# A change to a kernel

A Trainium2 kernel in raw Bass. Each change is traced through the code before it is run; then its result is given, and at the end why.

## The inputs

From the reference program:

~~~python
kernel_name = 'mk_xattn_seq_d4_seqx_r8_913f70'
~~~

The reference program's inputs, by name, type and shape:

~~~text
x: float32 [4, 512, 128]
ctx_2048: float32 [4, 77, 256]
mask_S_fk1: float32 [512]
mask_S_fk0: float32 [512]
L0_xattn_Wq: float32 [128, 1024]
L0_xattn_Wk: float32 [256, 1024]
L0_xattn_Wv: float32 [256, 1024]
L0_xattn_Wo: float32 [1024, 128]
L0_xattn_bo: float32 [128]
L0_xattn_token_indices_A: int32 [2]
L0_xattn_token_indices_B: int32 [2]
L1_xattn_wq: float32 [128, 128]
L1_xattn_wk: float32 [256, 32]
L1_xattn_wv: float32 [256, 32]
L1_xattn_wo: float32 [128, 128]
L1_xattn_norm_w: float32 [128]
L2_xattn_Wq: float32 [128, 1024]
L2_xattn_Wk: float32 [256, 1024]
L2_xattn_Wv: float32 [256, 1024]
L2_xattn_Wo: float32 [1024, 128]
L2_xattn_bo: float32 [128]
L2_xattn_token_indices_A: int32 [2]
L2_xattn_token_indices_B: int32 [2]
L3_xattn_Wq: float32 [128, 1024]
L3_xattn_Wk: float32 [256, 1024]
L3_xattn_Wv: float32 [256, 1024]
L3_xattn_Wo: float32 [1024, 128]
L3_xattn_bo: float32 [128]
L3_xattn_token_indices_A: int32 [2]
L3_xattn_token_indices_B: int32 [2]
~~~

## The kernel

This version passes the check below.

~~~python
from contextlib import ExitStack
import concourse.bass as bass
from concourse import mybir
F32 = mybir.dt.float32
F32R = mybir.dt.float32r
I32 = mybir.dt.int32
ALU = mybir.AluOpType
ACT = mybir.ActivationFunctionType
AX = mybir.AxisListType
LAYERS = 4
BATCH, SEQ, C = 4, 512, 128
KEYS, CTX = 77, 256
HEADS, HDIM = 16, 64
INNER = HEADS * HDIM
P = 128
TILES = BATCH * SEQ // P
TPB = SEQ // P
HK = HEADS * KEYS
BK = BATCH * KEYS
CHUNKS = [(c * P, min(P, HK - c * P)) for c in range((HK + P - 1) // P)]
QUADS = [CHUNKS[0:4], CHUNKS[4:8], CHUNKS[8:10]]
NQ = len(QUADS)
HPB = 4
HALF = 2 * HPB
OUT_PARTS = [(0, 3), (3, 6), (6, 8), (8, 10)]
KC = CTX // P
PAIRS = INNER // P
SUPPRESS = 20.0
RING = 3
MARKED = 4
N_WDMA = 7
N_CONST = 9
NORM_W, SCALE, MEAN, EPS, BO = range(5)
TURN_BANK, OUT_BANK = 4, 7
def core_steps(tiles):
    for s in tiles:
        if s >= 8 and s % TPB == 0:
            yield "residual", s // TPB - 2
        if s + 2 < TILES:
            yield "scores", s + 2
        if s + 1 < TILES:
            yield "softmax", s + 1
        if s >= TPB:
            yield "output", s - TPB
        yield "turn", s
        if s >= 8 and s % TPB == 1:
            yield "split", s // TPB - 2
START = [("scores", 0), ("vw", 0), ("vw", 1), ("scores", 1), ("softmax", 0), ("vw", 2), ("vw", 3)]
PREP = ([("turn_w", 0), ("kv", 0), ("kv", 1)]
        + [x for c in range(PAIRS) for x in ([("kv", c + 1)] if 1 <= c < PAIRS - 1 else []) + [("m", c)]]
        + [("w", c) for c in range(PAIRS)] + [("norm", 0)])
ATTEND = START + list(core_steps(range(TILES)))
SCHEDULE = (START + list(core_steps(range(14))) + PREP[0:1] + list(core_steps([14])) + PREP[1:3]
            + list(core_steps([15])) + PREP[3:4] + [("residual", 2), ("output", 12)] + PREP[4:6]
            + [("split", 2), ("output", 13)] + PREP[6:8] + [("output", 14)] + PREP[8:10] + [("output", 15)]
            + PREP[10:12] + [("residual", 3), ("split", 3)] + PREP[12:])
LAST = (ATTEND + [("residual", 2), ("output", 12), ("output", 13), ("final", 0), ("output", 14), ("final", 1),
                  ("output", 15), ("final", 2), ("residual", 3), ("final", 3)])
def build(nc, x, ctx, wq, wk, wv, wo, small, idx, masks, ident, key, keys, before, upto, out):
    with ExitStack() as stack:
        def sb(name, shape, dt=F32):
            return stack.enter_context(nc.sbuf_tensor(name, shape, dt))
        def sem(name):
            return stack.enter_context(nc.semaphore(name))
        ps = stack.enter_context(nc.psum_tensor("ps", [P, 8, 512], F32))
        ident_sb = sb("ident_sb", [P, P])
        x_sb = sb("x_sb", [P, TILES, C])
        xsq = x_sb[:].rearrange("p (b j) c -> p b (j c)", b=BATCH)
        xT = sb("xT", [P, BATCH, SEQ])
        xT_hi = sb("xT_hi", [P, BATCH, SEQ], F32R)
        xT_lo = sb("xT_lo", [P, BATCH, SEQ], F32R)
        ones = sb("ones", [P, 1])
        halfs = sb("halfs", [P, TILES])
        msum = sb("msum", [P, TILES])
        inv = sb("inv", [P, TILES])
        small_sb = sb("small_sb", [P, LAYERS, 5])
        rowscale = sb("rowscale", [P, LAYERS])
        ctx_sb = sb("ctx_sb", [KEYS, BATCH, CTX])
        ctxT = sb("ctxT", [P, KC, BK])
        wq_sb = sb("wq_sb", [P, INNER])
        wk_sb = sb("wk_sb", [P, KC, INNER])
        wv_sb = sb("wv_sb", [P, KC, INNER])
        wo_sb = sb("wo_sb", [P, PAIRS, C])
        wqT = sb("wqT", [P, PAIRS, C])
        kT = sb("kT", [P, 2, BK])
        m_hi = sb("m_hi", [P, BATCH, HEADS, KEYS], F32R)
        m_lo = sb("m_lo", [P, BATCH, HEADS, KEYS], F32R)
        vwT = sb("vwT", [P, BATCH, HEADS, KEYS])
        vw = sb("vw", [P, BATCH, len(CHUNKS), C])
        vT = vw[:, 0:2].rearrange("p b c n -> p (b c n)")[:, 0:PAIRS * BK].rearrange("p (c n) -> p c n", n=BK)
        prob = sb("prob", [P, RING, HK])
        mx = sb("mx", [P, RING, HEADS])
        tot = sb("tot", [P, RING, HEADS])
        rec = sb("rec", [P, RING, HEADS])
        pT = sb("pT", [P, 2, len(CHUNKS), SEQ])
        mask_sb = sb("mask_sb", [P, 2, TPB])
        side_bias = sb("side_bias", [P, 2, TPB])
        in_place = sb("in_place", [P, LAYERS, 2, MARKED])
        bias_a = sb("bias_a", [P, TPB, MARKED])
        bias = sb("bias", [P, TPB, MARKED])
        key_sb = sb("key_sb", [KEYS, 2])
        idx_sb = sb("idx_sb", [KEYS, LAYERS, 4], I32)
        idx_f = sb("idx_f", [KEYS, LAYERS, 4])
        hit = sb("hit", [KEYS, 2, LAYERS, 4])
        in_b = sb("in_b", [KEYS, LAYERS])
        not_b = sb("not_b", [KEYS, LAYERS])
        in_a = sb("in_a", [KEYS, LAYERS])
        marked = sb("marked", [KEYS, LAYERS])
        plain = sb("plain", [KEYS, LAYERS])
        slot = sb("slot", [KEYS, 3, LAYERS])
        sides = pT[0:KEYS, 0, 0:2].rearrange("p a n -> p (a n)").rearrange("p (l s n) -> p l s n", l=LAYERS, s=2)
        keys_sb = pT[0:KEYS, 0, 2, 0:KEYS]
        before_sb = pT[0:KEYS, 0, 3, 0:KEYS]
        upto_sb = pT[0:KEYS, 0, 4, 0:KEYS]
        order = sb("order", [KEYS, LAYERS, KEYS])
        s_const = sem("s_const")
        s_x = sem("s_x")
        s_weights = sem("s_weights")
        s_stored = sem("s_stored")
        s_half = sem("s_half")
        s_setup = sem("s_setup")
        s_ready = sem("s_ready")
        s_marked = sem("s_marked")
        s_cum_mm = sem("s_cum_mm")
        s_order = sem("s_order")
        s_ind_mm = sem("s_ind_mm")
        s_ind = sem("s_ind")
        s_bias = sem("s_bias")
        s_biased = sem("s_biased")
        s_xT_mm, s_xT_act, s_xT_dve = sem("s_xT_mm"), sem("s_xT_act"), sem("s_xT_dve")
        s_xhi, s_xlo = sem("s_xhi"), sem("s_xlo")
        s_xsq = sem("s_xsq")
        s_norm_mm, s_msum, s_inv = sem("s_norm_mm"), sem("s_msum"), sem("s_inv")
        s_wqs = sem("s_wqs")
        s_wqT_mm, s_wqT_act, s_wqT_dve = sem("s_wqT_mm"), sem("s_wqT_act"), sem("s_wqT_dve")
        s_ctx_mm, s_ctx_act, s_ctx_dve = sem("s_ctx_mm"), sem("s_ctx_act"), sem("s_ctx_dve")
        s_k_mm, s_k = sem("s_k_mm"), sem("s_k")
        s_v_mm, s_v = sem("s_v_mm"), sem("s_v")
        s_m_mm, s_mhi, s_mlo = sem("s_m_mm"), sem("s_mhi"), sem("s_mlo")
        s_w_mm, s_w_act, s_w_dve = sem("s_w_mm"), sem("s_w_act"), sem("s_w_dve")
        s_vw_mm, s_vw_act, s_vw_dve = sem("s_vw_mm"), sem("s_vw_act"), sem("s_vw_dve")
        s_scores = sem("s_scores")
        s_max = sem("s_max")
        s_shift = sem("s_shift")
        s_exp, s_sum, s_rec, s_prob = sem("s_exp"), sem("s_sum"), sem("s_rec"), sem("s_prob")
        s_pT_mm, s_pT = sem("s_pT_mm"), sem("s_pT")
        s_out = sem("s_out")
        s_resid = sem("s_resid")
        s_fin_mm, s_fin = sem("s_fin_mm"), sem("s_fin")
        x_dram = x.rearrange("b (t p) c -> p (b t) c", p=P)
        out_dram = out.rearrange("b (t p) c -> p (b t) c", p=P)
        block = stack.enter_context(nc.Block())
        def by_head(ap):
            return ap.rearrange("p (h k) -> p h k", k=KEYS)
        def by_batch(bank):
            return bank[:, 0:BK].rearrange("p (b k) -> p b k", k=KEYS)
        def half_banks(h):
            return ps[:, 2 * h:2 * h + 2, 0:HPB * KEYS].rearrange("p a (h k) -> p a h k", k=KEYS)
        def walk(schedule, l, does):
            for step, n in schedule:
                if step in does:
                    does[step](l + 1 if step in ("turn_w", "kv", "m", "w", "norm") else l, n)
        def run(engine, does):
            walk(PREP, -1, does)
            with engine.Fori(0, LAYERS - 1) as l:
                walk(SCHEDULE, l, does)
            walk(LAST, LAYERS - 1, does)
        def first(l):
            return isinstance(l, int) and l == 0
        @block.sync
        def _(sp):
            for b in range(BATCH):
                sp.dma_start(x_sb[:, TPB * b:TPB * (b + 1)], x_dram[:, TPB * b:TPB * (b + 1)]).then_inc(s_x, 16)
            for l in range(LAYERS):
                if l >= 1:
                    sp.wait_ge(s_wqs, l)
                    sp.wait_ge(s_w_mm, l * HEADS)
                sp.dma_start(wq_sb[:], wq[l]).then_inc(s_weights, 16)
                wk_l = wk[l].rearrange("(k p) n -> p k n", p=P)
                wv_l = wv[l].rearrange("(k p) n -> p k n", p=P)
                sp.dma_start(wk_sb[:, 0], wk_l[:, 0]).then_inc(s_weights, 16)
                sp.dma_start(wk_sb[:, 1], wk_l[:, 1]).then_inc(s_weights, 16)
                sp.dma_start(wv_sb[:, 0], wv_l[:, 0]).then_inc(s_weights, 16)
                sp.dma_start(wv_sb[:, 1], wv_l[:, 1]).then_inc(s_weights, 16)
                wo_l = wo[l].rearrange("(c p) n -> p c n", p=P)
                sp.dma_start(wo_sb[:, 0:4], wo_l[:, 0:4]).then_inc(s_weights, 16)
                sp.dma_start(wo_sb[:, 4:8], wo_l[:, 4:8]).then_inc(s_weights, 16)
            for b in range(BATCH):
                sp.wait_ge(s_fin, b + 1)
                sp.dma_start(out_dram[:, TPB * b:TPB * (b + 1)], x_sb[:, TPB * b:TPB * (b + 1)]).then_inc(s_stored, 16)
            sp.wait_ge(s_stored, 16 * BATCH)
        @block.tensor
        def _(pe):
            pe.wait_ge(s_const, 16 * N_CONST)
            pe.wait_ge(s_x, 16 * BATCH)
            for b in range(BATCH):
                for j in range(TPB):
                    mm = nc.tensor.transpose(ps[:, b, j * P:(j + 1) * P], x_sb[:, TPB * b + j], ident_sb[:])
                mm.then_inc(s_xT_mm, 1)
            pe.wait_ge(s_marked, 1)
            nc.tensor.matmul(ps[0:KEYS, 4, 0:LAYERS], before_sb, marked[:], start=True, stop=True)
            nc.tensor.matmul(ps[0:KEYS, 4, LAYERS:2 * LAYERS], upto_sb, marked[:],
                             start=True, stop=True).then_inc(s_cum_mm, 1)
            pe.wait_ge(s_order, 1)
            for l in range(LAYERS):
                for side in range(2):
                    at = (2 * l + side) * MARKED
                    mm = nc.tensor.matmul(ps[:, 5, at:at + MARKED], sides[:, l, side], order[:, l, 0:MARKED],
                                          start=True, stop=True)
            mm.then_inc(s_ind_mm, 1)
            def turn_w(l, _):
                pe.wait_ge(s_wqs, l + 1)
                if first(l):
                    pe.wait_ge(s_xT_act, 2)
                    pe.wait_ge(s_xT_dve, 2)
                else:
                    pe.wait_ge(s_shift, l * (2 * TILES) - 1)
                for half in range(2):
                    for i in range(4):
                        c = 4 * half + i
                        mm = nc.tensor.transpose(ps[:, half, i * P:(i + 1) * P], wq_sb[:, c * P:(c + 1) * P], ident_sb[:])
                    mm.then_inc(s_wqT_mm, 1)
                if not first(l):
                    pe.wait_ge(s_shift, l * (2 * TILES))
                for kc in range(KC):
                    for b in range(BATCH):
                        mm = nc.tensor.matmul(ps[:, 2 + kc, b * KEYS:(b + 1) * KEYS], ctx_sb[:, b, kc * P:(kc + 1) * P],
                                              order[:, l], start=True, stop=True)
                    mm.then_inc(s_ctx_mm, 1)
            def kv(l, c):
                if c == 0:
                    pe.wait_ge(s_weights, (l + 1) * (16 * N_WDMA))
                    pe.wait_ge(s_ctx_act, l + 1)
                    pe.wait_ge(s_ctx_dve, l + 1)
                    pe.wait_ge(s_wqT_act, l + 1)
                    pe.wait_ge(s_wqT_dve, l + 1)
                else:
                    pe.wait_ge(s_k, l * PAIRS + c)
                for kc in range(KC):
                    mm = nc.tensor.matmul(ps[:, 0, 0:BK], wk_sb[:, kc, c * P:(c + 1) * P], ctxT[:, kc],
                                          start=(kc == 0), stop=(kc == KC - 1))
                mm.then_inc(s_k_mm, 1)
                if c >= 1:
                    pe.wait_ge(s_v, l * PAIRS + c)
                for kc in range(KC):
                    mm = nc.tensor.matmul(ps[:, 1, 0:BK], wv_sb[:, kc, c * P:(c + 1) * P], ctxT[:, kc],
                                          start=(kc == 0), stop=(kc == KC - 1))
                mm.then_inc(s_v_mm, 1)
            def m(l, c):
                pe.wait_ge(s_k, l * PAIRS + (c + 1))
                for h in (2 * c, 2 * c + 1):
                    r = HDIM * (h % 2)
                    if h >= 2:
                        pe.wait_ge(s_mlo, l * HEADS + (h - 1))
                    nc.tensor.matmul(ps[:, 2 + h % 2, 0:BK], wqT[r:r + HDIM, c], kT[r:r + HDIM, c % 2],
                                     start=True, stop=True).then_inc(s_m_mm, 1)
            def w(l, c):
                if c == 0:
                    pe.wait_ge(s_v, l * PAIRS + PAIRS)
                for h in (2 * c, 2 * c + 1):
                    r = HDIM * (h % 2)
                    if h >= 2:
                        pe.wait_ge(s_w_act if h % 2 else s_w_dve, l * PAIRS + c)
                    if first(l) and h < 2:
                        pe.wait_ge(s_ind, 1)
                    nc.tensor.matmul(ps[:, 4 + h % 2, 0:BK], wo_sb[r:r + HDIM, c], vT[r:r + HDIM, c],
                                     start=True, stop=True).then_inc(s_w_mm, 1)
            def norm(l, _):
                pe.wait_ge(s_xsq, (l + 1) * BATCH)
                for t in range(TILES):
                    mm = nc.tensor.matmul(ps[:, OUT_BANK, t:t + 1], xsq[:, t // TPB, (t % TPB) * P:(t % TPB + 1) * P],
                                          ones[:], start=True, stop=True)
                mm.then_inc(s_norm_mm, 1)
            def vw_turn(l, b):
                if b == 0:
                    pe.wait_ge(s_w_act, l * PAIRS + PAIRS)
                    pe.wait_ge(s_w_dve, l * PAIRS + PAIRS)
                flat = vwT[:, b].rearrange("p h k -> p (h k)")
                for q, quad in enumerate(QUADS):
                    f = NQ * b + q
                    if f >= 3:
                        pe.wait_ge(s_vw_act if f % 2 else s_vw_dve, l * 6 + (f - 1) // 2)
                    for i, (at, n) in enumerate(quad):
                        mm = nc.tensor.transpose(ps[0:n, TURN_BANK + f % 3, i * P:(i + 1) * P], flat[:, at:at + n],
                                                 ident_sb[:])
                    mm.then_inc(s_vw_mm, 1)
            def scores(l, t):
                b, j = t // TPB, t % TPB
                if t == 0:
                    pe.wait_ge(s_mlo, l * HEADS + HEADS)
                    pe.wait_ge(s_v, l * PAIRS + PAIRS)
                if j == 0:
                    pe.wait_ge(s_xlo, l * BATCH + (b + 1))
                hi, lo = xT_hi[:, b, j * P:(j + 1) * P], xT_lo[:, b, j * P:(j + 1) * P]
                for half in range(2):
                    if t >= 1:
                        pe.wait_ge(s_shift, l * (2 * TILES) + (2 * t + half - 1))
                    for i in range(2):
                        n, h0 = 2 * half + i, HALF * half + HPB * i
                        bank = ps[:, n, 0:HPB * KEYS]
                        cols_hi = m_hi[:, b, h0:h0 + HPB].rearrange("p h k -> p (h k)")
                        cols_lo = m_lo[:, b, h0:h0 + HPB].rearrange("p h k -> p (h k)")
                        nc.tensor.matmul(bank, hi, cols_hi, start=True, stop=False)
                        nc.tensor.matmul(bank, hi, cols_lo, start=False, stop=False)
                        mm = nc.tensor.matmul(bank, lo, cols_hi, start=False, stop=True)
                    mm.then_inc(s_scores, 1)
            def turn(l, t):
                pe.wait_ge(s_prob, l * TILES + (t + 1))
                if t == 0:
                    pe.wait_ge(s_vw_act, l * 6 + 6)
                    pe.wait_ge(s_vw_dve, l * 6 + 6)
                for q, quad in enumerate(QUADS):
                    n = NQ * t + q
                    if t >= 1:
                        pe.wait_ge(s_pT, l * (NQ * TILES) + (n - 2))
                    for i, (at, rows) in enumerate(quad):
                        mm = nc.tensor.transpose(ps[0:rows, TURN_BANK + q, i * P:(i + 1) * P],
                                                 prob[:, t % RING, at:at + rows], ident_sb[:])
                    mm.then_inc(s_pT_mm, 1)
            def output(l, part):
                b = part // TPB
                if part % TPB == 0:
                    pe.wait_ge(s_pT, l * (NQ * TILES) + NQ * TPB * (b + 1))
                    if b == 0:
                        pe.wait_ge(s_msum, l + 1)
                    else:
                        pe.wait_ge(s_resid, l * BATCH + b)
                for c in range(*OUT_PARTS[part % TPB]):
                    rows = CHUNKS[c][1]
                    mm = nc.tensor.matmul(ps[:, OUT_BANK], vw[0:rows, b, c], pT[0:rows, b % 2, c],
                                          start=(c == 0), stop=(c == len(CHUNKS) - 1))
                if part % TPB == TPB - 1:
                    mm.then_inc(s_out, 1)
            def final(l, b):
                pe.wait_ge(s_resid, LAYERS * BATCH - BATCH + b + 1)
                pe.wait_ge(s_shift, LAYERS * 2 * TILES)
                for j in range(TPB):
                    mm = nc.tensor.transpose(ps[:, b, j * P:(j + 1) * P], xT[:, b, j * P:(j + 1) * P], ident_sb[:])
                mm.then_inc(s_fin_mm, 1)
            run(pe, {"turn_w": turn_w, "kv": kv, "m": m, "w": w, "norm": norm, "vw": vw_turn,
                     "scores": scores, "turn": turn, "output": output, "final": final})
        @block.scalar
        def _(act):
            for dst, src in ((idx_sb[:], idx), (key_sb[:], key), (keys_sb, keys), (ident_sb[:], ident),
                             (small_sb[:], small), (before_sb, before), (upto_sb, upto),
                             (ctx_sb[:], ctx.rearrange("b k d -> k b d")), (mask_sb[:], masks)):
                act.dma_start(dst, src).then_inc(s_const, 16)
            for b in (0, 2):
                act.wait_ge(s_xT_mm, b + 1)
                nc.scalar.copy(xT[:, b], ps[:, b]).then_inc(s_xT_act, 1)
            def split(l, b):
                act.wait_ge(s_resid, l * BATCH + (b + 1))
                nc.scalar.copy(xT_hi[:, b], xT[:, b]).then_inc(s_xhi, 1)
            for b in range(BATCH):
                act.wait_ge(s_xT_dve if b % 2 else s_xT_act, b // 2 + 1)
                nc.scalar.copy(xT_hi[:, b], xT[:, b]).then_inc(s_xhi, 1)
            def turn_w(l, _):
                act.wait_ge(s_wqT_mm, l * 2 + 1)
                nc.scalar.copy(wqT[:, 0:4].rearrange("p c n -> p (c n)"), ps[:, 0]).then_inc(s_wqT_act, 1)
                act.wait_ge(s_ctx_mm, l * 2 + 1)
                nc.scalar.copy(ctxT[:, 0], ps[:, 2, 0:BK]).then_inc(s_ctx_act, 1)
            def kv(l, c):
                act.wait_ge(s_k_mm, l * PAIRS + (c + 1))
                if c >= 2:
                    act.wait_ge(s_m_mm, l * HEADS + 2 * (c - 1))
                nc.scalar.copy(kT[:, c % 2], ps[:, 0, 0:BK]).then_inc(s_k, 1)
            def m(l, c):
                for h in (2 * c, 2 * c + 1):
                    act.wait_ge(s_m_mm, l * HEADS + (h + 1))
                    nc.scalar.copy(m_hi[:, :, h], by_batch(ps[:, 2 + h % 2])).then_inc(s_mhi, 1)
            def w(l, c):
                h = 2 * c + 1
                act.wait_ge(s_w_mm, l * HEADS + (h + 1))
                nc.scalar.copy(vwT[:, :, h], by_batch(ps[:, 5])).then_inc(s_w_act, 1)
            def keep_vw(l, b):
                for f in range(NQ * b, NQ * b + NQ):
                    if f % 2 == 0:
                        act.wait_ge(s_vw_mm, l * (NQ * BATCH) + (f + 1))
                        copy_quad(nc.scalar.copy, vw[:, b], f % NQ, ps[:, TURN_BANK + f % 3]).then_inc(s_vw_act, 1)
            def exp(l, t):
                if t == 0:
                    act.wait_ge(s_inv, l + 1)
                act.wait_ge(s_shift, l * (2 * TILES) + 2 * (t + 1))
                nc.scalar.activation(prob[:, t % RING], prob[:, t % RING], ACT.Exp, scale=inv[:, t:t + 1]
                                     ).then_inc(s_exp, 1)
            def keep_pT(l, t):
                b, j = t // TPB, t % TPB
                if j == 0 and b >= 2:
                    act.wait_ge(s_out, l * BATCH + (b - 1))
                if t == 0 and not first(l):
                    act.wait_ge(s_out, l * BATCH)
                for q in range(NQ):
                    n = NQ * t + q
                    act.wait_ge(s_pT_mm, l * (NQ * TILES) + (n + 1))
                    copy_quad(nc.scalar.copy, pT[:, b % 2, :, j * P:(j + 1) * P], q, ps[:, TURN_BANK + q]
                              ).then_inc(s_pT, 1)
            def final(l, b):
                if b % 2 == 0:
                    act.wait_ge(s_fin_mm, b + 1)
                    if b:
                        act.wait_ge(s_fin, b)
                    nc.scalar.copy(x_sb[:, TPB * b:TPB * (b + 1)].rearrange("p t c -> p (t c)"), ps[:, b]).then_inc(s_fin, 1)
            run(act, {"turn_w": turn_w, "kv": kv, "m": m, "w": w, "vw": keep_vw, "softmax": exp, "turn": keep_pT,
                      "split": split, "final": final})
        @block.vector
        def _(dve):
            done = [0]
            def chain(ins):
                done[0] += 1
                ins.then_inc(s_setup, 1)
                dve.wait_ge(s_setup, done[0])
            dve.wait_ge(s_const, 16 * N_CONST)
            chain(nc.vector.tensor_copy(idx_f[:], idx_sb[:]))
            for w in range(2):
                last = nc.vector.tensor_scalar(hit[:, w], idx_f[:], key_sb[:, w:w + 1], None, ALU.is_equal)
            chain(last)
            chain(nc.vector.tensor_tensor(hit[:, 0], hit[:, 0], hit[:, 1], ALU.max))
            nc.vector.tensor_tensor(in_b[:], hit[:, 0, :, 2], hit[:, 0, :, 3], ALU.max)
            chain(nc.vector.tensor_tensor(in_a[:], hit[:, 0, :, 0], hit[:, 0, :, 1], ALU.max))
            chain(nc.vector.tensor_scalar(not_b[:], in_b[:], -1.0, 1.0, ALU.mult, ALU.add))
            chain(nc.vector.tensor_tensor(in_a[:], in_a[:], not_b[:], ALU.mult))
            nc.vector.tensor_tensor(marked[:], in_a[:], in_b[:], ALU.add).then_inc(s_marked, 1)
            dve.wait_ge(s_marked, 1)
            chain(nc.vector.tensor_scalar(plain[:], marked[:], -1.0, 1.0, ALU.mult, ALU.add))
            nc.vector.tensor_copy(sides[:, :, 0], in_a[:].unsqueeze(2).to_broadcast([KEYS, LAYERS, P]))
            nc.vector.tensor_copy(sides[:, :, 1], in_b[:].unsqueeze(2).to_broadcast([KEYS, LAYERS, P]))
            dve.wait_ge(s_cum_mm, 1)
            nc.vector.tensor_tensor(slot[:, 0], ps[0:KEYS, 4, 0:LAYERS], marked[:], ALU.mult)
            chain(nc.vector.scalar_tensor_tensor(slot[:, 1], ps[0:KEYS, 4, LAYERS:2 * LAYERS], key_sb[:, 0:1], plain[:],
                                                 ALU.add, ALU.mult))
            chain(nc.vector.tensor_tensor(slot[:, 2], slot[:, 0], slot[:, 1], ALU.add))
            for l in range(LAYERS):
                last = nc.vector.tensor_scalar(order[:, l], keys_sb, slot[:, 2, l:l + 1], None, ALU.is_equal)
            last.then_inc(s_order, 1)
            nc.vector.tensor_tensor(rowscale[:], small_sb[:, :, NORM_W], small_sb[:, :, SCALE], ALU.mult).then_inc(s_ready, 1)
            for b in (1, 3):
                dve.wait_ge(s_xT_mm, b + 1)
                nc.vector.tensor_copy(xT[:, b], ps[:, b]).then_inc(s_xT_dve, 1)
            chain(nc.vector.tensor_scalar(side_bias[:], mask_sb[:], 1.0, SUPPRESS, ALU.subtract, ALU.mult))
            dve.wait_ge(s_ind_mm, 1)
            nc.vector.tensor_copy(in_place[:].rearrange("p l s j -> p (l s j)"), ps[:, 5, 0:LAYERS * 2 * MARKED]
                                  ).then_inc(s_ind, 1)
            dve.wait_ge(s_ind, 1)
            def token_bias(l):
                wide = [P, TPB, MARKED]
                for side, to in ((0, bias_a), (1, bias)):
                    last = nc.vector.tensor_tensor(to[:], side_bias[:, side].unsqueeze(2).to_broadcast(wide),
                                                   in_place[:, bass.ds(l, 1), side].to_broadcast(wide), ALU.mult)
                last.then_inc(s_bias, 1)
                dve.wait_ge(s_bias, l * 2 + 1)
                nc.vector.tensor_tensor(bias[:], bias[:], bias_a[:], ALU.add).then_inc(s_bias, 1)
            def scale_wq(l):
                dve.wait_ge(s_weights, (l + 1) * (16 * N_WDMA))
                nc.vector.tensor_scalar(wq_sb[:], wq_sb[:], rowscale[:, bass.ds(l, 1)], None, ALU.mult).then_inc(s_wqs, 1)
            def turn_w(l, _):
                scale_wq(l)
                dve.wait_ge(s_wqT_mm, l * 2 + 2)
                nc.vector.tensor_copy(wqT[:, 4:8].rearrange("p c n -> p (c n)"), ps[:, 1]).then_inc(s_wqT_dve, 1)
                dve.wait_ge(s_ctx_mm, l * 2 + 2)
                nc.vector.tensor_copy(ctxT[:, 1], ps[:, 3, 0:BK]).then_inc(s_ctx_dve, 1)
            def kv(l, c):
                dve.wait_ge(s_v_mm, l * PAIRS + (c + 1))
                nc.vector.tensor_copy(vT[:, c], ps[:, 1, 0:BK]).then_inc(s_v, 1)
            def m(l, c):
                for h in (2 * c, 2 * c + 1):
                    dve.wait_ge(s_mhi, l * HEADS + (h + 1))
                    nc.vector.tensor_tensor(m_lo[:, :, h], by_batch(ps[:, 2 + h % 2]), m_hi[:, :, h].bitcast(F32),
                                            ALU.subtract).then_inc(s_mlo, 1)
            def w(l, c):
                h = 2 * c
                dve.wait_ge(s_w_mm, l * HEADS + (h + 1))
                nc.vector.tensor_copy(vwT[:, :, h], by_batch(ps[:, 4])).then_inc(s_w_dve, 1)
            def norm(l, _):
                dve.wait_ge(s_norm_mm, l + 1)
                nc.vector.tensor_scalar(msum[:], ps[:, OUT_BANK, 0:TILES], small_sb[:, bass.ds(l, 1), MEAN],
                                        small_sb[:, bass.ds(l, 1), EPS], ALU.mult, ALU.add).then_inc(s_msum, 1)
                token_bias(l)
            def keep_vw(l, b):
                for f in range(NQ * b, NQ * b + NQ):
                    if f % 2:
                        dve.wait_ge(s_vw_mm, l * (NQ * BATCH) + (f + 1))
                        copy_quad(nc.vector.tensor_copy, vw[:, b], f % NQ, ps[:, TURN_BANK + f % 3]).then_inc(s_vw_dve, 1)
            def shift(l, t):
                at = l * (2 * TILES) + 2 * t
                wide = [P, 2, HPB]
                own_max = [mx[:, t % RING, HALF * half:HALF * (half + 1)].rearrange("p (a h) -> p a h", a=2)
                           for half in range(2)]
                if t == 0:
                    dve.wait_ge(s_bias, l * 2 + 2)
                for half in range(2):
                    dve.wait_ge(s_scores, at + (half + 1))
                    places = half_banks(half)[:, :, :, 0:MARKED]
                    nc.vector.tensor_tensor(places, places,
                                            bias[:, t % TPB].unsqueeze(1).unsqueeze(1).to_broadcast(wide + [MARKED]),
                                            ALU.add).then_inc(s_biased, 1)
                for half in range(2):
                    dve.wait_ge(s_biased, at + (half + 1))
                    nc.vector.tensor_reduce(own_max[half], half_banks(half), AX.X, ALU.max).then_inc(s_max, 1)
                if t >= RING:
                    dve.wait_ge(s_pT_mm, l * (NQ * TILES) + NQ * (t - RING + 1))
                for half in range(2):
                    dve.wait_ge(s_max, at + (half + 1))
                    to = prob[:, t % RING, HALF * KEYS * half:HALF * KEYS * (half + 1)]
                    nc.vector.tensor_tensor(to.rearrange("p (a h k) -> p a h k", a=2, k=KEYS), half_banks(half),
                                            own_max[half].unsqueeze(3).to_broadcast(wide + [KEYS]),
                                            ALU.subtract).then_inc(s_shift, 1)
            def denominators(l, t):
                dve.wait_ge(s_exp, l * TILES + (t + 1))
                nc.vector.tensor_reduce(tot[:, t % RING], by_head(prob[:, t % RING]), AX.X, ALU.add).then_inc(s_sum, 1)
                dve.wait_ge(s_sum, l * TILES + (t + 1))
                nc.vector.reciprocal(rec[:, t % RING], tot[:, t % RING]).then_inc(s_rec, 1)
            def residual(l, b):
                dve.wait_ge(s_out, l * BATCH + (b + 1))
                nc.vector.scalar_tensor_tensor(xT[:, b], ps[:, OUT_BANK], small_sb[:, bass.ds(l, 1), BO], xT[:, b],
                                               ALU.add, ALU.add).then_inc(s_resid, 1)
            def final(l, b):
                if b % 2:
                    dve.wait_ge(s_fin_mm, b + 1)
                    dve.wait_ge(s_fin, b)
                    nc.vector.tensor_copy(x_sb[:, TPB * b:TPB * (b + 1)].rearrange("p t c -> p (t c)"), ps[:, b]
                                          ).then_inc(s_fin, 1)
            run(dve, {"turn_w": turn_w, "kv": kv, "m": m, "w": w, "norm": norm, "vw": keep_vw, "scores": shift,
                      "softmax": denominators, "residual": residual, "final": final})
        @block.gpsimd
        def _(pool):
            nc.gpsimd.memset(ones[:], 1.0)
            nc.gpsimd.memset(halfs[:], -0.5).then_inc(s_half, 1)
            pool.wait_ge(s_half, 1)
            def halve_and_square(b):
                nc.gpsimd.tensor_tensor(xT_lo[:, b], xT[:, b], xT_hi[:, b].bitcast(F32), ALU.subtract).then_inc(s_xlo, 1)
                nc.gpsimd.tensor_tensor(xsq[:, b], xT[:, b], xT[:, b], ALU.mult).then_inc(s_xsq, 1)
            for b in range(BATCH):
                pool.wait_ge(s_xhi, b + 1)
                halve_and_square(b)
            def split(l, b):
                pool.wait_ge(s_xhi, (l + 1) * BATCH + (b + 1))
                halve_and_square(b)
            def norm(l, _):
                pool.wait_ge(s_msum, l + 1)
                nc.gpsimd.tensor_tensor(inv[:], msum[:], halfs[:], ALU.pow).then_inc(s_inv, 1)
            def normalise(l, t):
                pool.wait_ge(s_rec, l * TILES + (t + 1))
                nc.gpsimd.tensor_tensor(by_head(prob[:, t % RING]), by_head(prob[:, t % RING]),
                                        rec[:, t % RING].unsqueeze(2).to_broadcast([P, HEADS, KEYS]),
                                        ALU.mult).then_inc(s_prob, 1)
            run(pool, {"softmax": normalise, "split": split, "norm": norm})
def copy_quad(copy, dst, q, bank):
    full = [c for c in range(4 * q, min(4 * q + 4, len(CHUNKS))) if CHUNKS[c][1] == P]
    last = copy(dst[:, full[0]:full[-1] + 1], bank[:, 0:len(full) * P].rearrange("p (c n) -> p c n", n=P))
    for c in range(4 * q + len(full), min(4 * q + 4, len(CHUNKS))):
        rows, at = CHUNKS[c][1], (c - 4 * q) * P
        last = copy(dst[0:rows, c], bank[0:rows, at:at + P])
    return last
def lay_out(inputs):
    import numpy as np
    def heads64(w, axis):
        shape = list(w.shape)
        shape[axis:axis + 1] = [HEADS, HDIM]
        full = np.zeros(shape, w.dtype)
        small = list(w.shape)
        small[axis:axis + 1] = [HEADS, w.shape[axis] // HEADS]
        at = [slice(None)] * len(shape)
        at[axis + 1] = slice(0, w.shape[axis] // HEADS)
        full[tuple(at)] = w.reshape(small)
        shape = list(w.shape)
        shape[axis] = INNER
        return full.reshape(shape)
    def repeated(w):
        kv = 4
        d = w.shape[1] // kv
        return np.repeat(w.reshape(w.shape[0], kv, d), HEADS // kv, axis=1).reshape(w.shape[0], HEADS * d)
    big = ("L0_xattn_", "L2_xattn_", "L3_xattn_")
    a = {k: np.asarray(v) for k, v in inputs.items()}
    def stack(name, one):
        return np.stack([a[big[0] + name], one, a[big[1] + name], a[big[2] + name]])
    d = {"x": a["x"], "ctx": a["ctx_2048"]}
    d["wq"] = stack("Wq", heads64(a["L1_xattn_wq"], 1))
    d["wk"] = stack("Wk", heads64(repeated(a["L1_xattn_wk"]), 1))
    d["wv"] = stack("Wv", heads64(repeated(a["L1_xattn_wv"]), 1))
    d["wo"] = stack("Wo", heads64(a["L1_xattn_wo"], 0))
    zeros, ones = np.zeros((C,), np.float32), np.ones((C,), np.float32)
    plain, normed = (HDIM ** -0.5, 0.0, 1.0), (8 ** -0.5, 1.0 / C, 1e-5)
    small = np.zeros((P, LAYERS, 5), np.float32)
    small[:, :, NORM_W] = np.stack([ones, a["L1_xattn_norm_w"], ones, ones], axis=1)
    small[:, :, SCALE:EPS + 1] = np.array([plain, normed, plain, plain], np.float32)
    small[:, :, BO] = stack("bo", zeros).T
    d["small"] = small
    none = np.full((2,), -1000, np.int32)
    rows = [np.concatenate([a[name + "token_indices_A"], a[name + "token_indices_B"]] if name else [none, none])
            for name in ("L0_xattn_", None, "L2_xattn_", "L3_xattn_")]
    d["idx"] = np.broadcast_to(np.stack(rows), (KEYS, LAYERS, 4))
    d["masks"] = np.stack([a["mask_S_fk1"], a["mask_S_fk0"]]).reshape(2, TPB, P).transpose(2, 0, 1)
    d["ident"] = np.eye(P, dtype=np.float32)
    at = np.arange(KEYS, dtype=np.float32)
    d["key"] = np.stack([at, at - KEYS], axis=1)
    d["keys"] = np.broadcast_to(at, (KEYS, KEYS))
    d["before"] = (at[:, None] < at[None, :]).astype(np.float32)
    d["upto"] = (at[:, None] >= at[None, :]).astype(np.float32)
    return d
def kernel(**inputs):
    import numpy as np
    import concourse.bacc as bacc
    from concourse.bass_utils import run_bass_kernel_spmd
    nc = bacc.Bacc("TRN2", target_bir_lowering=False, num_devices=1)
    arrays, aps = {}, {}
    for name, value in lay_out(inputs).items():
        value = np.ascontiguousarray(value)
        arrays[f"in_{name}"] = value
        aps[name] = nc.dram_tensor(f"in_{name}", value.shape, mybir.dt.from_np(value.dtype), kind="ExternalInput").ap()
    out = nc.dram_tensor("out_x", (BATCH, SEQ, C), F32, kind="ExternalOutput").ap()
    build(nc, out=out, **aps)
    result = run_bass_kernel_spmd(nc, [arrays], core_ids=[0])
    return result.results[0]["out_x"]
~~~

## The check

Each version is built for the chip and then run in the instruction-level simulator with its race detector on. The run must end, and the outputs must be finite and agree with the reference within bounds. A version can fail by a data race, a semaphore race, a deadlock, NaN or inf, wrong values, a read of memory that it has not written, or a refusal by the build. The simulator fills memory that was never written with NaN and refuses most reads of bytes that still belong to an earlier tile. The race detector takes semaphore waits and drains, with what follows from them, as order. Queue order serves between TensorE's matmuls and transposes, except in the row-tile case below; on another engine it does not order a compute instruction's write after an earlier compute instruction's read, whatever the distance. It also counts as data races, when nothing orders them, two engines on one PSUM bank and 32-partition quadrant, reads included; two matmuls from different row tiles of one tiling mode into one bank and quadrant; and two Pool instructions in which different Q7 cores both read or both write the same 16 partitions, the cores being counted from each operand's start partition. A wait on an engine's compute instruction covers its earlier compute instructions. Most reads of SBUF or PSUM bytes last written under another tensor's name are refused, padding included.

## Change 1, to the kernel above

~~~diff
--- before.py
+++ after.py
@@ -26,36 +26,40 @@
 KC = CTX // P
 PAIRS = INNER // P
 SUPPRESS = 20.0
-RING = 3
+RING = 4
 MARKED = 4
 N_WDMA = 7
 N_CONST = 9
 NORM_W, SCALE, MEAN, EPS, BO = range(5)
 TURN_BANK, OUT_BANK = 4, 7
-def core_steps(tiles):
-    for s in tiles:
-        if s >= 8 and s % TPB == 0:
-            yield "residual", s // TPB - 2
-        if s + 2 < TILES:
-            yield "scores", s + 2
-        if s + 1 < TILES:
-            yield "softmax", s + 1
-        if s >= TPB:
-            yield "output", s - TPB
-        yield "turn", s
-        if s >= 8 and s % TPB == 1:
-            yield "split", s // TPB - 2
-START = [("scores", 0), ("vw", 0), ("vw", 1), ("scores", 1), ("softmax", 0), ("vw", 2), ("vw", 3)]
-PREP = ([("turn_w", 0), ("kv", 0), ("kv", 1)]
-        + [x for c in range(PAIRS) for x in ([("kv", c + 1)] if 1 <= c < PAIRS - 1 else []) + [("m", c)]]
-        + [("w", c) for c in range(PAIRS)] + [("norm", 0)])
-ATTEND = START + list(core_steps(range(TILES)))
-SCHEDULE = (START + list(core_steps(range(14))) + PREP[0:1] + list(core_steps([14])) + PREP[1:3]
-            + list(core_steps([15])) + PREP[3:4] + [("residual", 2), ("output", 12)] + PREP[4:6]
-            + [("split", 2), ("output", 13)] + PREP[6:8] + [("output", 14)] + PREP[8:10] + [("output", 15)]
-            + PREP[10:12] + [("residual", 3), ("split", 3)] + PREP[12:])
-LAST = (ATTEND + [("residual", 2), ("output", 12), ("output", 13), ("final", 0), ("output", 14), ("final", 1),
-                  ("output", 15), ("final", 2), ("residual", 3), ("final", 3)])
+def tile_step(s):
+    steps = [("residual", s // TPB - 2)] if s >= 8 and s % TPB == 0 else []
+    steps += [("scores", s + 3)] if s + 3 < TILES else []
+    steps += [("softmax", s + 2)] if s + 2 < TILES else []
+    steps += [("output", s - TPB)] if s >= TPB else []
+    steps += [("turn", s)]
+    steps += [("split", s // TPB - 2)] if s >= 8 and s % TPB == 1 else []
+    return steps
+def now(*steps):
+    return [(step, n, 0) for step, n in steps]
+def ahead(*steps):
+    return [(step, n, 1) for step, n in steps]
+REST = ahead(("norm", 0), ("scores", 0), ("w", 0), ("w", 1), ("w", 2), ("scores", 1), ("w", 3), ("w", 4), ("softmax", 0),
+             ("w", 5), ("w", 6), ("scores", 2), ("w", 7), ("vw", 0), ("softmax", 1), ("vw", 1), ("vw", 2), ("vw", 3))
+FIRST = (ahead(("scale", 0), ("turn_w", 0), ("kv", 0), ("kv", 1))
+         + [x for c in range(PAIRS) for x in (ahead(("kv", c + 1)) if 1 <= c < PAIRS - 1 else []) + ahead(("m", c))]
+         + REST)
+LAYER = (
+    [x for s in range(13) for x in now(*tile_step(s)) + (ahead(("scale", 0)) if s == 10 else [])]
+    + now(("output", 9)) + ahead(("turn_w", 0)) + now(("softmax", 15), ("turn", 13), ("split", 1)) + ahead(("kv", 0))
+    + now(("output", 10), ("turn", 14)) + ahead(("kv", 1)) + now(("output", 11), ("turn", 15))
+    + ahead(("m", 0), ("kv", 2)) + now(("residual", 2), ("output", 12)) + ahead(("m", 1), ("kv", 3))
+    + now(("split", 2), ("output", 13)) + ahead(("m", 2), ("kv", 4)) + now(("output", 14))
+    + ahead(("m", 3), ("kv", 5)) + now(("output", 15)) + ahead(("m", 4), ("kv", 6))
+    + now(("residual", 3), ("split", 3)) + ahead(("m", 5), ("kv", 7), ("m", 6), ("m", 7)) + REST)
+LAST = [x for s in range(TILES) for x in now(*tile_step(s)) if x[0] != "split"] + now(
+    ("residual", 2), ("output", 12), ("output", 13), ("final", 0), ("output", 14), ("final", 1),
+    ("output", 15), ("final", 2), ("residual", 3), ("final", 3))
 def build(nc, x, ctx, wq, wk, wv, wo, small, idx, masks, ident, key, keys, before, upto, out):
     with ExitStack() as stack:
         def sb(name, shape, dt=F32):
@@ -82,10 +86,10 @@
         wv_sb = sb("wv_sb", [P, KC, INNER])
         wo_sb = sb("wo_sb", [P, PAIRS, C])
         wqT = sb("wqT", [P, PAIRS, C])
-        kT = sb("kT", [P, 2, BK])
         m_hi = sb("m_hi", [P, BATCH, HEADS, KEYS], F32R)
         m_lo = sb("m_lo", [P, BATCH, HEADS, KEYS], F32R)
         vwT = sb("vwT", [P, BATCH, HEADS, KEYS])
+        kT = vwT[:, 0:2].rearrange("p b h k -> p (b h k)").rearrange("p (c n) -> p c n", n=BK)
         vw = sb("vw", [P, BATCH, len(CHUNKS), C])
         vT = vw[:, 0:2].rearrange("p b c n -> p (b c n)")[:, 0:PAIRS * BK].rearrange("p (c n) -> p c n", n=BK)
         prob = sb("prob", [P, RING, HK])
@@ -93,25 +97,37 @@
         tot = sb("tot", [P, RING, HEADS])
         rec = sb("rec", [P, RING, HEADS])
         pT = sb("pT", [P, 2, len(CHUNKS), SEQ])
+        used = [0]
+        def scratch(*shape):
+            size = 1
+            for n in shape:
+                size *= n
+            at = used[0]
+            used[0] += size
+            flat = pT[0:KEYS, 1].rearrange("p c n -> p (c n)")[:, at:at + size]
+            if len(shape) == 1:
+                return flat
+            names = "abc"[:len(shape)]
+            return flat.rearrange(f"p ({' '.join(names)}) -> p {' '.join(names)}", **dict(zip(names, shape)))
         mask_sb = sb("mask_sb", [P, 2, TPB])
         side_bias = sb("side_bias", [P, 2, TPB])
         in_place = sb("in_place", [P, LAYERS, 2, MARKED])
         bias_a = sb("bias_a", [P, TPB, MARKED])
         bias = sb("bias", [P, TPB, MARKED])
-        key_sb = sb("key_sb", [KEYS, 2])
+        key_sb = scratch(2)
         idx_sb = sb("idx_sb", [KEYS, LAYERS, 4], I32)
-        idx_f = sb("idx_f", [KEYS, LAYERS, 4])
-        hit = sb("hit", [KEYS, 2, LAYERS, 4])
-        in_b = sb("in_b", [KEYS, LAYERS])
-        not_b = sb("not_b", [KEYS, LAYERS])
-        in_a = sb("in_a", [KEYS, LAYERS])
-        marked = sb("marked", [KEYS, LAYERS])
-        plain = sb("plain", [KEYS, LAYERS])
-        slot = sb("slot", [KEYS, 3, LAYERS])
-        sides = pT[0:KEYS, 0, 0:2].rearrange("p a n -> p (a n)").rearrange("p (l s n) -> p l s n", l=LAYERS, s=2)
-        keys_sb = pT[0:KEYS, 0, 2, 0:KEYS]
-        before_sb = pT[0:KEYS, 0, 3, 0:KEYS]
-        upto_sb = pT[0:KEYS, 0, 4, 0:KEYS]
+        idx_f = scratch(LAYERS, 4)
+        hit = scratch(2, LAYERS, 4)
+        in_b = scratch(LAYERS)
+        not_b = scratch(LAYERS)
+        in_a = scratch(LAYERS)
+        marked = scratch(LAYERS)
+        plain = scratch(LAYERS)
+        slot = scratch(3, LAYERS)
+        sides = scratch(LAYERS, 2, P)
+        keys_sb = scratch(KEYS)
+        before_sb = scratch(KEYS)
+        upto_sb = scratch(KEYS)
         order = sb("order", [KEYS, LAYERS, KEYS])
         s_const = sem("s_const")
         s_x = sem("s_x")
@@ -157,13 +173,13 @@
         def half_banks(h):
             return ps[:, 2 * h:2 * h + 2, 0:HPB * KEYS].rearrange("p a (h k) -> p a h k", k=KEYS)
         def walk(schedule, l, does):
-            for step, n in schedule:
+            for step, n, later in schedule:
                 if step in does:
-                    does[step](l + 1 if step in ("turn_w", "kv", "m", "w", "norm") else l, n)
+                    does[step](l + later, n)
         def run(engine, does):
-            walk(PREP, -1, does)
+            walk(FIRST, -1, does)
             with engine.Fori(0, LAYERS - 1) as l:
-                walk(SCHEDULE, l, does)
+                walk(LAYER, l, does)
             walk(LAST, LAYERS - 1, does)
         def first(l):
             return isinstance(l, int) and l == 0
@@ -198,8 +214,8 @@
                     mm = nc.tensor.transpose(ps[:, b, j * P:(j + 1) * P], x_sb[:, TPB * b + j], ident_sb[:])
                 mm.then_inc(s_xT_mm, 1)
             pe.wait_ge(s_marked, 1)
-            nc.tensor.matmul(ps[0:KEYS, 4, 0:LAYERS], before_sb, marked[:], start=True, stop=True)
-            nc.tensor.matmul(ps[0:KEYS, 4, LAYERS:2 * LAYERS], upto_sb, marked[:],
+            nc.tensor.matmul(ps[0:KEYS, 4, 0:LAYERS], before_sb, marked, start=True, stop=True)
+            nc.tensor.matmul(ps[0:KEYS, 4, LAYERS:2 * LAYERS], upto_sb, marked,
                              start=True, stop=True).then_inc(s_cum_mm, 1)
             pe.wait_ge(s_order, 1)
             for l in range(LAYERS):
@@ -252,7 +268,7 @@
                     r = HDIM * (h % 2)
                     if h >= 2:
                         pe.wait_ge(s_mlo, l * HEADS + (h - 1))
-                    nc.tensor.matmul(ps[:, 2 + h % 2, 0:BK], wqT[r:r + HDIM, c], kT[r:r + HDIM, c % 2],
+                    nc.tensor.matmul(ps[:, 2 + h % 2, 0:BK], wqT[r:r + HDIM, c], kT[r:r + HDIM, c],
                                      start=True, stop=True).then_inc(s_m_mm, 1)
             def w(l, c):
                 if c == 0:
@@ -341,7 +357,7 @@
                      "scores": scores, "turn": turn, "output": output, "final": final})
         @block.scalar
         def _(act):
-            for dst, src in ((idx_sb[:], idx), (key_sb[:], key), (keys_sb, keys), (ident_sb[:], ident),
+            for dst, src in ((idx_sb[:], idx), (key_sb, key), (keys_sb, keys), (ident_sb[:], ident),
                              (small_sb[:], small), (before_sb, before), (upto_sb, upto),
                              (ctx_sb[:], ctx.rearrange("b k d -> k b d")), (mask_sb[:], masks)):
                 act.dma_start(dst, src).then_inc(s_const, 16)
@@ -361,9 +377,7 @@
                 nc.scalar.copy(ctxT[:, 0], ps[:, 2, 0:BK]).then_inc(s_ctx_act, 1)
             def kv(l, c):
                 act.wait_ge(s_k_mm, l * PAIRS + (c + 1))
-                if c >= 2:
-                    act.wait_ge(s_m_mm, l * HEADS + 2 * (c - 1))
-                nc.scalar.copy(kT[:, c % 2], ps[:, 0, 0:BK]).then_inc(s_k, 1)
+                nc.scalar.copy(kT[:, c], ps[:, 0, 0:BK]).then_inc(s_k, 1)
             def m(l, c):
                 for h in (2 * c, 2 * c + 1):
                     act.wait_ge(s_m_mm, l * HEADS + (h + 1))
@@ -410,23 +424,23 @@
                 ins.then_inc(s_setup, 1)
                 dve.wait_ge(s_setup, done[0])
             dve.wait_ge(s_const, 16 * N_CONST)
-            chain(nc.vector.tensor_copy(idx_f[:], idx_sb[:]))
+            chain(nc.vector.tensor_copy(idx_f, idx_sb[:]))
             for w in range(2):
-                last = nc.vector.tensor_scalar(hit[:, w], idx_f[:], key_sb[:, w:w + 1], None, ALU.is_equal)
+                last = nc.vector.tensor_scalar(hit[:, w], idx_f, key_sb[:, w:w + 1], None, ALU.is_equal)
             chain(last)
             chain(nc.vector.tensor_tensor(hit[:, 0], hit[:, 0], hit[:, 1], ALU.max))
-            nc.vector.tensor_tensor(in_b[:], hit[:, 0, :, 2], hit[:, 0, :, 3], ALU.max)
-            chain(nc.vector.tensor_tensor(in_a[:], hit[:, 0, :, 0], hit[:, 0, :, 1], ALU.max))
-            chain(nc.vector.tensor_scalar(not_b[:], in_b[:], -1.0, 1.0, ALU.mult, ALU.add))
-            chain(nc.vector.tensor_tensor(in_a[:], in_a[:], not_b[:], ALU.mult))
-            nc.vector.tensor_tensor(marked[:], in_a[:], in_b[:], ALU.add).then_inc(s_marked, 1)
+            nc.vector.tensor_tensor(in_b, hit[:, 0, :, 2], hit[:, 0, :, 3], ALU.max)
+            chain(nc.vector.tensor_tensor(in_a, hit[:, 0, :, 0], hit[:, 0, :, 1], ALU.max))
+            chain(nc.vector.tensor_scalar(not_b, in_b, -1.0, 1.0, ALU.mult, ALU.add))
+            chain(nc.vector.tensor_tensor(in_a, in_a, not_b, ALU.mult))
+            nc.vector.tensor_tensor(marked, in_a, in_b, ALU.add).then_inc(s_marked, 1)
             dve.wait_ge(s_marked, 1)
-            chain(nc.vector.tensor_scalar(plain[:], marked[:], -1.0, 1.0, ALU.mult, ALU.add))
-            nc.vector.tensor_copy(sides[:, :, 0], in_a[:].unsqueeze(2).to_broadcast([KEYS, LAYERS, P]))
-            nc.vector.tensor_copy(sides[:, :, 1], in_b[:].unsqueeze(2).to_broadcast([KEYS, LAYERS, P]))
+            chain(nc.vector.tensor_scalar(plain, marked, -1.0, 1.0, ALU.mult, ALU.add))
+            nc.vector.tensor_copy(sides[:, :, 0], in_a.unsqueeze(2).to_broadcast([KEYS, LAYERS, P]))
+            nc.vector.tensor_copy(sides[:, :, 1], in_b.unsqueeze(2).to_broadcast([KEYS, LAYERS, P]))
             dve.wait_ge(s_cum_mm, 1)
-            nc.vector.tensor_tensor(slot[:, 0], ps[0:KEYS, 4, 0:LAYERS], marked[:], ALU.mult)
-            chain(nc.vector.scalar_tensor_tensor(slot[:, 1], ps[0:KEYS, 4, LAYERS:2 * LAYERS], key_sb[:, 0:1], plain[:],
+            nc.vector.tensor_tensor(slot[:, 0], ps[0:KEYS, 4, 0:LAYERS], marked, ALU.mult)
+            chain(nc.vector.scalar_tensor_tensor(slot[:, 1], ps[0:KEYS, 4, LAYERS:2 * LAYERS], key_sb[:, 0:1], plain,
                                                  ALU.add, ALU.mult))
             chain(nc.vector.tensor_tensor(slot[:, 2], slot[:, 0], slot[:, 1], ALU.add))
             for l in range(LAYERS):
@@ -449,11 +463,10 @@
                 last.then_inc(s_bias, 1)
                 dve.wait_ge(s_bias, l * 2 + 1)
                 nc.vector.tensor_tensor(bias[:], bias[:], bias_a[:], ALU.add).then_inc(s_bias, 1)
-            def scale_wq(l):
+            def scale_wq(l, _):
                 dve.wait_ge(s_weights, (l + 1) * (16 * N_WDMA))
                 nc.vector.tensor_scalar(wq_sb[:], wq_sb[:], rowscale[:, bass.ds(l, 1)], None, ALU.mult).then_inc(s_wqs, 1)
             def turn_w(l, _):
-                scale_wq(l)
                 dve.wait_ge(s_wqT_mm, l * 2 + 2)
                 nc.vector.tensor_copy(wqT[:, 4:8].rearrange("p c n -> p (c n)"), ps[:, 1]).then_inc(s_wqT_dve, 1)
                 dve.wait_ge(s_ctx_mm, l * 2 + 2)
@@ -519,7 +532,7 @@
                     dve.wait_ge(s_fin, b)
                     nc.vector.tensor_copy(x_sb[:, TPB * b:TPB * (b + 1)].rearrange("p t c -> p (t c)"), ps[:, b]
                                           ).then_inc(s_fin, 1)
-            run(dve, {"turn_w": turn_w, "kv": kv, "m": m, "w": w, "norm": norm, "vw": keep_vw, "scores": shift,
+            run(dve, {"scale": scale_wq, "turn_w": turn_w, "kv": kv, "m": m, "w": w, "norm": norm, "vw": keep_vw, "scores": shift,
                       "softmax": denominators, "residual": residual, "final": final})
         @block.gpsimd
         def _(pool):
~~~

### Trace

1. Hunks in order.
 - `RING` 3→4: `prob`, `mx`, `tot`, `rec` gain a slot.
 - The schedule becomes `tile_step`, `FIRST`, `LAYER`, `LAST`. Scores run three tiles ahead. Norm, scores 0–2, softmax 0–1 and vw of the next layer move into `REST`, and a `scale` step is added.
 - `kT` becomes a view of `vwT[:, 0:2]` with one 308-column slot per c.
 - `scratch` moves the setup arrays into `pT[0:KEYS, 1]`.
 - `walk` takes `later` from each entry.
 - `m` reads `kT[..., c]`. ACT `kv` loses its `s_m_mm` wait.
 - `scale_wq` leaves `turn_w`.
 - `[:]` is dropped from the scratch names.

2. Does SBUF fit?
 - ident 512 + x 8192 + three xT 24576 = 33280; small constants 292; ctx_sb 4096 and ctxT 2464 make 40132.
 - Weights 4096+8192+8192+4096 and wqT 4096 make 68804.
 - m_hi, m_lo and vwT, 3×19712, make 127940; vw 20480 makes 148420.
 - prob 4×4928 = 19712 makes 168132; mx, tot and rec 768 make 168900; pT 40960 makes 209860; masks, biases, idx and order 1616 make 211476.
 - About 212,800 bytes are usable, so about 1,300 bytes remain. Padding the few tiny tensors costs about a hundred bytes. It fits.

3. Scratch. Sizes are 2+16+32+5·4+12+1024+3·77 = 1337 of 5120 words, at disjoint offsets. DMAs and VectorE write them under the name `pT`, and every first read follows `s_const`, `s_marked`, `s_order` or a `chain`. When does `keep_pT` overwrite slot 1? The first time is t=4, after a wait on `s_pT_mm`. TensorE issued those transposes after its indicator matmuls and after `s_order`, which comes after VectorE's last read of `keys_sb` and `slot`. Closed.

4. `kT` in `vwT`. 8·308 = 2464 = 2·16·77, an exact fit.
 - Can ACT's kT write meet an older `vwT` read? `act.wait_ge(s_k_mm, ...)` stands behind a kv matmul that TensorE issues after the previous layer's `vw_turn` transposes, and the check lets such a wait cover earlier ones.
 - Can `w` overwrite kT before `m` reads it? The VectorE and ACT copies wait `s_w_mm`, and all `w` matmuls follow `("m", 7)`.
 - Was the removed wait needed? It guarded reuse of slot c%2; each c now has its own slot. Write against write goes through TensorE, which waited `s_k` before `m` and `s_w_act`/`s_w_dve` before `vw`.

5. `vT` in `vw[:, 0:2]`. `ahead(("kv", 0))` follows turn 13. Outputs 0–7, which read batches 0 and 1, end at step 11. VectorE waits `s_v_mm`, so it is ordered. `vw(0)` comes after `w(7)`, so the last vT reads precede `keep_vw`; outputs 12–15 precede REST, so batches 2 and 3 are free as well.

6. Ring of four. `if t >= RING: dve.wait_ge(s_pT_mm, ... NQ * (t - RING + 1))`.
 - t=4 at step 1 needs 3, which is turn 0 at step 0. t=10 at step 7 needs 21, turn 6 at step 6. t=15 at step 12 needs 36, turn 11 at step 11. No cycle.
 - For t=0..3 of the next layer no such wait runs. Are turns 12–15 done? `s_scores` follows them on TensorE, and scores 0 is in REST after turn 15.
 - `tot` and `rec` of tile t−4: Pool waited `s_rec`, TensorE waited `s_prob`, and VectorE then waits on TensorE before `denominators(t)`. A same-engine write after read is therefore ordered by semaphores.

7. PSUM.
 - `turn_w` writes banks 0 and 1 after `s_shift` 32(l+1)−1 in loop terms, and banks 2 and 3 after 32(l+1). Shift 15 sits at step 12 and `turn_w` comes after output 9.
 - `kv(0)` waits for all four evacuations. `m` uses banks 2 and 3 after the ctx copies, with row tiles 0 and 64 in separate banks.
 - Scores 0 reuse 0–3 after `s_v` = 8, `s_mlo` = 16 and `s_k` = 8, the last waited by `m(7)`.
 - `w` now alternates with scores: banks 4 and 5 against 0–3, disjoint. Turn 15's copies from 4–6 were waited for by output 12 (`s_pT` 192 per layer).
 - Norm writes bank 7. Its `s_xsq` wait leads back through split 3 to `s_resid`, after VectorE's read. Output 0 waits `s_msum`. No conflict appears.

8. Values rewritten early.
 - `bias` for the next layer is written in norm; its last readers raised `s_biased`, which `shift(15)` itself waits for.
 - `inv` is rewritten by Pool after normalise 15, which waited `s_rec` and thereby exp 15. `msum` passes through `s_norm_mm`, behind Pool's earlier instructions.
 - `xT_hi` and `xT_lo` of batch 1 are rewritten at split 1 after `s_resid`, hence after scores 4–7.
 - `m_hi` and `m_lo` are rewritten after scores 15.

9. Deadlock in REST, per engine.
 - TensorE: norm, scores 0, w 0–2, scores 1, w 3–4, w 5–6, scores 2, w 7, vw. VectorE runs the same order with denominators 0 after w4 and 1 after vw 0. ACT runs exp 0 after w4 and exp 1 after vw 0. Pool runs norm, then normalise 0 and 1.
 - Scores 1 needs shift 0, which VectorE has before w0. Exp 0 needs `s_inv` and shift 0. Scores 2 needs shift 1, before w3. vw 1's f=3 needs ACT's f=0 copy, before exp 1. All move.

10. Deadlock at the layer tail and counts.
 - `scale` follows step 10. It needs the next layer's weights, whose DMAs wait `s_wqs` and `s_w_mm` of this layer's values, both already reached. TensorE's `turn_w` then finds `s_wqs`.
 - ACT reaches split 1 before `kv(0)`; residual 1 is at step 12, so it advances. Turn 15 needs normalise 15, which Pool runs before split 1.
 - `later` gives l+1 for exactly the prepared steps, and FIRST uses layer 0 as an integer, so `first(l)` still holds for `turn_w` and `w`. Loop turns with l=0 wait on `s_out` 0, which is harmless.

11. LAST. Tiles 3–15 are scored, softmax 2–15 runs, and the others came from REST of layer 2. Dropped splits leave no later wait on `s_xhi`, `s_xlo` or `s_xsq`. `final` waits `s_resid` and every `s_shift`, so banks 0–3 and `xT` are ready. `x_sb` was last read by norm's matmuls, earlier on TensorE.

12. Weighing. Nothing found fails. The riskiest new access is ACT's `kT` copy into `vwT`, closed by `act.wait_ge(s_k_mm, l * PAIRS + (c + 1))`; the next is the space margin of about 1.3 KiB. The forecast is a pass, with a small residue for an unnoticed ordering in the interleaved schedule.

Verdict before the run: it passes the check (chance of passing: 85 in 100).

### Result

The version passed the check.

## Why change 1 passed

A near version deadlocked:

~~~text
DeadlockException: Deadlock detected!
simulate(): machine quiescent with 47 timeline(s) still parked — deadlock:
  core 0 I-1215: parked on SemWait { wait: SyncWait { sync_type: semaphore, id: 119, ant_name: Some("s_xsq"), wait_mode: sem_ge_reg, wait_value: None, wait_reg: Some("PE_tmp_1212") }, receive_overhead_ns: 29 }
  core 0 I-2377: parked on SemWait { wait: SyncWait { sync_type: semaphore, id: 137, ant_name: Some("s_w_mm"), wait_mode: sem_ge_reg, wait_value: None, wait_reg: Some("Activation_tmp_2284") }, receive_overhead_ns: 8 }
[cut]
~~~

From that version to this one:

~~~diff
--- before.py
+++ after.py
@@ -52,5 +52,5 @@
 LAYER = (
     [x for s in range(13) for x in now(*tile_step(s)) + (ahead(("scale", 0)) if s == 10 else [])]
-    + now(("output", 9)) + ahead(("turn_w", 0)) + now(("softmax", 15), ("turn", 13)) + ahead(("kv", 0))
+    + now(("output", 9)) + ahead(("turn_w", 0)) + now(("softmax", 15), ("turn", 13), ("split", 1)) + ahead(("kv", 0))
     + now(("output", 10), ("turn", 14)) + ahead(("kv", 1)) + now(("output", 11), ("turn", 15))
     + ahead(("m", 0), ("kv", 2)) + now(("residual", 2), ("output", 12)) + ahead(("m", 1), ("kv", 3))
@@ -58,5 +58,5 @@
     + ahead(("m", 3), ("kv", 5)) + now(("output", 15)) + ahead(("m", 4), ("kv", 6))
     + now(("residual", 3), ("split", 3)) + ahead(("m", 5), ("kv", 7), ("m", 6), ("m", 7)) + REST)
-LAST = [x for s in range(TILES) for x in now(*tile_step(s))] + now(
+LAST = [x for s in range(TILES) for x in now(*tile_step(s)) if x[0] != "split"] + now(
     ("residual", 2), ("output", 12), ("output", 13), ("final", 0), ("output", 14), ("final", 1),
     ("output", 15), ("final", 2), ("residual", 3), ("final", 3))
~~~

The easiest break was the norm of the next layer in the loop. It waits `pe.wait_ge(s_xsq, (l + 1) * BATCH)`, so on the first loop trip norm(1) needs 8. The setup loops over `range(BATCH)` before `run` supply 4, and each loop trip must supply four splits.

`tile_step` emits split 0 at s = 9 and split 1 at s = 13. `LAYER` calls it only for `range(13)`, so it yields split 0 alone. Splits 2 and 3 are written by hand, and `("split", 1)` after `("turn", 13)` supplies the fourth.

The near version lacks that entry. ACT then raises `s_xhi` to 4 + 3 = 7, Pool's split 3 waits for 8, and `s_xsq` stops at 6. The message agrees: the wait on `s_xsq` has a PE register and never passes, and ACT is parked on `s_w_mm`, because `w` follows norm on TensorE. Pool's wait is not in the printed part, so that link is likely, from the count.

The other differing line drops splits from `LAST`. There Pool would square into `x_sb`, which `final` also writes; that effect is not run, since the loop stops first.

The deciding rule comes from the code: a semaphore must receive as many increments as its waits count.

On a chip. No chip run of this version is shown, and a pass in the simulator leaves that open.

The trace in hindsight. The forecast was right. Steps 8 and 10 put split 1 in the order, and step 7 has the `s_xsq` wait reaching back to split 3, but no step counts four splits a trip against the 8 that norm(1) needs, the place where the near version hung. Step 7 is false in "`s_pT` 192 per layer": each turn adds 3, so a layer adds NQ × TILES = 48, and output 12 waits for l × 48 + 48; its conclusion stands. The space total of 211476 bytes recounts. The pass settles the doubt on fit, and the doubt on the interleaved order in the simulator only. Step 2's padding of "about a hundred bytes" is a guess.

To carry over. When a generated loop schedule is shortened and its tail written by hand, list every step the generator would have emitted there, and count each semaphore's increments per trip against every wait that relies on them, in the same trip or the next.
